# A change to a kernel

A Trainium2 kernel in raw Bass. Each change is traced through the code before it is run; then its result is given, and at the end why.

## The inputs

From the reference program:

~~~python
kernel_name = 'mk_conv_seq_d2_conv_nchw192_r2_618e9b'
~~~

The reference program's inputs, by name, type and shape:

~~~text
x: float32 [4, 96, 32, 32]
L0_conv_gamma: float32 [96]
L0_conv_beta: float32 [96]
L0_conv_W_in: float32 [96, 384]
L0_conv_conv_w: float32 [192, 4]
L0_conv_conv_b: float32 [192]
L0_conv_W_xproj: float32 [192, 38]
L0_conv_W_dt: float32 [6, 192]
L0_conv_b_dt: float32 [192]
L0_conv_A_log: float32 [192, 16]
L0_conv_D: float32 [192]
L0_conv_W_out: float32 [192, 96]
L1_conv_bn_gamma: float32 [96]
L1_conv_bn_beta: float32 [96]
L1_conv_qkv_w: float32 [288, 96]
L1_conv_qkv_b: float32 [288]
L1_conv_dm_w: float32 [49, 32, 7, 7]
L1_conv_dm_b: float32 [49]
L1_conv_rel_bias: float32 [49, 6]
L1_conv_proj_w: float32 [96, 96]
L1_conv_proj_b: float32 [96]
L1_conv_c1_w: float32 [384, 96]
L1_conv_c1_b: float32 [384]
L1_conv_c2_w: float32 [96, 384]
L1_conv_c2_b: float32 [96]
~~~

## The kernel

This version passes the check below. Parts that the changes do not touch are left out, as marked.

~~~python
from contextlib import ExitStack
import concourse.bass as bass
from concourse import mybir
import numpy as np
F32 = mybir.dt.float32
BF16 = mybir.dt.bfloat16
ALU = mybir.AluOpType
ACT = mybir.ActivationFunctionType
AX = mybir.AxisListType
B, C, H, W = 4, 96, 32, 32
L = H * W
HALF = L // 2
E_IN, N_ST, RANK, TAPS = 192, 16, 6, 4
PAD = TAPS - 1
E_LO, E_HI = 128, E_IN - 128
PAIR_ROWS = E_HI
LN_EPS = 1e-5
A_RING, H_RING, HC_RING, C_RING, SUM_LAG = 3, 3, 4, 4, 3
ROWS = 3 * 2 * N_ST + RANK
LOADS = [4, 7, 12, 8]
HEADS, HD, WIN = 6, 16, 7
K2 = WIN * WIN
R = WIN // 2
HP = H + 2 * R
V_ROW = HD * HP
IMAGES = B * HEADS
PAIRS = IMAGES // 2
TILES = IMAGES // 4
X4_ROWS = H + 4
X4_RING = 6
G_BANKS = 4
BN_EPS = 1e-5
BN_VAR, BN_DONE = 2 * B + 1, 2 * B + 7
L1_LOADS = [7, 12]
DVE_ROWS = (5, 5, 5, 5, 5, 4)
DVE_MLP = {(4, 4): ((0, 0),), (5, 0): ((0, 8),), (5, 1): ((1, 0),), (5, 2): ((1, 8), (2, 0)), (5, 3): ((2, 8),)}
LAST_TILE = [(HEADS * b + HEADS - 1) // 4 for b in range(B)]
def scan_order(ap, direction):
    return ap if direction == 0 else ap[:, ::-1]
def cols(th, n=HALF):
    return slice(th * n, (th + 1) * n)
TILE_ORDER = [("L", 0, 0), ("L", 1, 0), ("H", 0, 0), ("L", 0, 1), ("L", 1, 1), ("H", 0, 1),
              ("L", 2, 0), ("H", 1, 0), ("L", 3, 0), ("L", 2, 1), ("H", 1, 1), ("L", 3, 1)]
N_TILES = len(TILE_ORDER)
UNITS = N_TILES * N_ST
XR_SLOT = (0, 1, 2, 3, 4, 5, 3, 6, 0, 4, 1, 5)
XR_TILES = 7
STEPS = {"conv": TAPS, "xp": 2}
FIRST = [("cen", 0), ("var", 0), ("cen", 1), ("var", 1), ("conv", 0), ("conv", 2), ("xp", 0, 0), ("dt", 0),
         ("conv", 1)]
PLAN = [
# ... lines 52 to 68 left out
LAST = [("out", 5, 3, 0), ("out", 5, 3, 1)]
JOBS = [f + (th,) for f in FIRST for th in range(2)] + [p[1:] for p in PLAN] + LAST
DONE_AT = {p[1:]: p[0] + STEPS.get(p[1], 1) for p in PLAN}
CONVS = [j[1] for j in JOBS if j[0] == "conv" and j[2] == 0]
SEQS = [j[1:3] for j in JOBS if j[0] == "xp" and j[3] == 0]
SKIP_AT = (42, 60, 75, 142, 158, 171)
def group_tiles(g):
    return 6 * (g // 3) + g % 3, 6 * (g // 3) + g % 3 + 3
def tile_rows(t, b):
    return slice(0, E_LO) if TILE_ORDER[t][0] == "L" else slice(E_HI * (b % 2), E_HI * (b % 2) + E_HI)
def seq_slot(b, d):
    return 2 * (b % 2) + d
def tile_seqs(t):
    kind, i, d = TILE_ORDER[t]
    return [(i, d)] if kind == "L" else [(2 * i, d), (2 * i + 1, d)]
def tile_of(kind, i, d):
    return TILE_ORDER.index((kind, i, d))
def mamba(nc, t, x1, c_d):
    with ExitStack() as ctx:
        def sb(name, shape, dt=F32):
            return ctx.enter_context(nc.sbuf_tensor(name, shape, dt))
        def ps(name, shape):
            return ctx.enter_context(nc.psum_tensor(name, shape, F32))
        def sem(name):
            return ctx.enter_context(nc.semaphore(name))
# ... lines 94 to 130 left out
        left_dve = sem("left_dve")
# ... lines 132 to 142 left out
        soft = sem("soft")
# ... lines 144 to 156 left out
        def J(*job):
            return JOBS.index(job) + 1
        def bank(*job):
            return f_ps[:, J(*job) % 2, :]
        def left(eng, n):
            same = [j for j in JOBS[:n] if (j[0] == "out") == (JOBS[n - 1][0] == "out")]
            eng.wait_ge(left_dve if JOBS[n - 1][0] == "out" else left_act, len(same))
        def xr_of(t):
            return xr[:, XR_SLOT[t], :]
        def kind_of(t):
            return 0 if TILE_ORDER[t][0] == "L" else 1
        @block.sync
        def _(sp):
            def both(column, name):
                return [(column[:, 0:1], t[name][0:E_LO]), (column[0:E_HI, 1:2], t[name][E_LO:E_IN]),
                        (column[E_HI:128, 1:2], t[name][E_LO:E_IN])]
            groups = [
                [(x1[:, 0, :], t["x"][0]), (center[:, :, :], t["center"]), (norm[:, 0:1], t["gamma"]),
                 (norm[:, 1:2], t["beta"])],
                [(x1[:, 1, :], t["x"][1]),
                 (conv_w_rows.rearrange("p j e -> p (j e)"), t["conv_w"].to_broadcast([C, TAPS * E_IN])),
                 (w_in, t["W_in"][:, 0:E_IN]), (w_z[:, :], t["W_in"][:, E_IN:])] + both(conv_b, "conv_b"),
                [(w_x[:, 0, :], t["W_xproj"][0:E_LO]), (w_x[0:E_HI, 1, :], t["W_xproj"][E_LO:E_IN]),
                 (w_x[E_HI:128, 1, :], t["W_xproj"][E_LO:E_IN]), (w_dt[ROWS - RANK:ROWS, :], t["W_dt"]),
                 (pick_f, t["pick"]), (ident[:, :], t["ident"]), (a_neg[:, 0, :], t["A_log"][0:E_LO]),
                 (a_neg[0:E_HI, 1, :], t["A_log"][E_LO:E_IN]), (a_neg[E_HI:128, 1, :], t["A_log"][E_LO:E_IN])] +
                both(b_dt, "b_dt"),
                [(w_out[:, 0, :], t["W_out"][0:E_LO]), (w_out[0:E_HI, 1, :], t["W_out"][E_LO:E_IN]),
                 (w_out[E_HI:128, 1, :], t["W_out"][E_LO:E_IN])] + both(d_skip, "D") +
                [(x1[:, b, :], t["x"][b]) for b in (2, 3)],
            ]
            assert [len(g) for g in groups] == LOADS
            for group, done in zip(groups, loaded):
                for dst, src in group:
                    sp.dma_start(dst, src).then_inc(done, 16)
            for k in range(UNITS):
                tile, n = divmod(k, N_ST)
                if n == 0:
                    for b, d in tile_seqs(tile):
                        sp.wait_ge(c_stored[seq_slot(b, d)], 16 * (b // 2 + 1))
                if k >= C_RING:
                    sp.wait_ge(hc_done, k - C_RING + 1)
                kind, i, d = TILE_ORDER[tile]
                if kind == "L":
                    sp.dma_start(c_rep[:, k % C_RING, :], c_d[2 * i + d, n:n + 1, :].to_broadcast([128, L]))\
                        .then_inc(c_in[k % C_RING], 16)
                else:
                    for part in range(2):
                        sp.dma_start(c_rep[E_HI * part:E_HI * part + E_HI, k % C_RING, :],
                                     c_d[2 * (2 * i + part) + d, n:n + 1, :].to_broadcast([E_HI, L]))\
                            .then_inc(c_in[k % C_RING], 16)
        def c_loads(k):
            return sum(len(tile_seqs(i // N_ST)) for i in range(k % C_RING, k + 1, C_RING))
        @block.tensor
        def _(pe):
            def free(n):
                if n > 2:
                    left(pe, n - 2)
            def norm_job(name, b, th):
                n = J(name, b, th)
                free(n)
                if name == "cen":
                    pe.matmul(bank(name, b, th)[0:C, :], center[:, 0, :], x1[:, b, cols(th)], start=True,
                              stop=True).then_inc(job_done, 1)
                else:
                    pe.wait_ge(squared, 2 * b + th + 1)
                    pe.matmul(bank(name, b, th)[0:C, :], center[:, 1, :], var[:, cols(th)], start=True,
                              stop=True).then_inc(job_done, 1)
            def conv_job(tile, th, j):
# ... lines 226 to 228 left out
                if j == 0:
                    free(J("conv", tile, th))
                    pe.wait_ge(normalised, (i if kind == "L" else 2 * i + 1) + 1)
                if kind == "L":
                    mm = pe.matmul(out, w_taps[:, j, 0:E_LO], xn[:, i, s:s + HALF], start=(j == 0),
# ... lines 234 to 238 left out
                if j == TAPS - 1:
                    mm.then_inc(job_done, 1)
            def xp_job(b, d, th, part):
                out = bank("xp", b, d, th)[0:ROWS, :]
# ... lines 243 to 252 left out
            def dt_job(tile, th):
                n = J("dt", tile, th)
                free(n)
                rank = slice(ROWS - RANK, ROWS)
                for b, d in tile_seqs(tile):
                    left(pe, J("xp", b, d, 1))
                    w = w_dt[rank, 0:E_LO] if kind_of(tile) == 0 else w_dt[rank, E_LO:E_IN]
                    mm = pe.matmul(bank("dt", tile, th)[tile_rows(tile, b), :], w,
                                   dbc[rank, seq_slot(b, d), cols(th)], start=True, stop=True)
                mm.then_inc(job_done, 1)
            def z_job(g, th):
                n = J("z", g, th)
                free(n)
                tile = group_tiles(g)[0]
                for b, _ in tile_seqs(tile):
                    w = w_z[:, 0:E_LO] if kind_of(tile) == 0 else w_z[:, E_LO:E_IN]
                    mm = pe.matmul(bank("z", g, th)[tile_rows(tile, b), :], w,
                                   xn[:, b, PAD + th * HALF:PAD + th * HALF + HALF], start=True, stop=True)
                mm.then_inc(job_done, 1)
            def out_job(g, b, th):
                n = J("out", g, b, th)
                free(n)
                tile = group_tiles(g)[0]
                rows = tile_rows(tile, b)
                pe.wait_ge(gated, g + 1)
                pe.matmul(bank("out", g, b, th)[0:C, :], w_out[rows, kind_of(tile), :], y[rows, g % 3, cols(th)],
                          start=True, stop=True).then_inc(job_done, 1)
# ... lines 280 to 360 left out
        def _(act):
            def leave(job, out, src, func=ACT.Identity, **kw):
                act.wait_ge(job_done, J(*job))
                nc.scalar.activation(out, src, func, **kw).then_inc(left_act, 1)
            def xi(b, s):
                return xn[:, b, PAD + s.start:PAD + s.stop]
            def center_left(b, th):
                if b >= 1:
                    act.wait_ge(inverse, b)
                leave(("cen", b, th), xi(b, cols(th)), bank("cen", b, th)[0:C, :])
                left(act, J("cen", b, th))
                if b >= 1:
                    act.wait_ge(scaled, b)
                nc.scalar.activation(var[:, cols(th)], xi(b, cols(th)), ACT.Square).then_inc(squared, 1)
            def variance_left(b, th):
                leave(("var", b, th), var[:, cols(th)], bank("var", b, th)[0:C, :], ACT.Ln, bias=norm[:, 2:3])
                if th == 1:
                    left(act, J("var", b, 1))
                    nc.scalar.activation(var[:, :], var[:, :], ACT.Exp, scale=-0.5).then_inc(inverse, 1)
            def affine(b):
                act.wait_ge(scaled, b + 1)
                nc.scalar.activation(xi(b, cols(0, L)), xi(b, cols(0, L)), ACT.Identity, scale=norm[:, 0:1],
                                     bias=norm[:, 1:2]).then_inc(normalised, 1)
# ... lines 384 to 396 left out
            def silu(tile):
                left(act, J("conv", tile, 1))
                nc.scalar.activation(xr_of(tile), xr_of(tile), ACT.Silu).then_inc(xr_ready, 1)
# ... lines 400 to 412 left out
            def middle(b, d):
                slot, i = seq_slot(b, d), SEQS.index((b, d))
                act.wait_ge(st_rest, i + 1)
                if i:
                    act.wait_ge(st_done, i)
                nc.scalar.activation(st[64:96, slot, :], dbc[64:96, slot, :], ACT.Copy).then_inc(st_mid, 1)
                nc.scalar.activation(mid[0:32, :], dbc[0:32, slot, :], ACT.Copy).then_inc(st_mid, 1)
# ... lines 420 to 431 left out
            def softplus(tile):
                left(act, J("dt", tile, 1))
                nc.scalar.activation(t3[:, :], t3[:, :], ACT.Exp, scale=-1.0).then_inc(soft_act, 1)
                act.wait_ge(soft_act, 2 * tile + 1)
                nc.scalar.activation(t4[:, :], t3[:, :], ACT.Ln, bias=1.0).then_inc(soft_act, 1)
            def z_left(g, th):
                if g and th == 0:
                    act.wait_ge(gated, g)
                leave(("z", g, th), z[:, cols(th)], bank("z", g, th))
                if th == 1:
                    left(act, J("z", g, 1))
                    nc.scalar.activation(z[:, :], z[:, :], ACT.Silu).then_inc(z_ready, 1)
# ... lines 444 to 466 left out
            def decay(k):
                if k >= UNITS:
                    return
                tile, n = divmod(k, N_ST)
                if n == 0:
                    act.wait_ge(soft, 5 * tile + 4)
                if k >= A_RING:
                    act.wait_ge(scanned, k - A_RING + 1)
                nc.scalar.activation(a[:, k % A_RING, :], dt[:, tile % 2, :], ACT.Exp,
                                     scale=a_neg[:, kind_of(tile), n:n + 1]).then_inc(exp_done, 1)
            def copy_y(k):
                tile, n = divmod(k - SUM_LAG, N_ST)
                if n == 0 and 0 < tile <= N_TILES and TILE_ORDER[tile - 1][2] == 0:
                    g = 3 * ((tile - 1) // 6) + (tile - 1) % 3
                    act.wait_ge(summed, N_ST * tile)
                    if g >= 3:
                        for b, _ in tile_seqs(group_tiles(g - 3)[0]):
                            act.wait_ge(job_done, J("out", g - 3, b, 1))
                    nc.scalar.activation(y[:, g % 3, :], y_ps[:, :], ACT.Copy).then_inc(y_copied, 1)
            act.wait_ge(loaded[0], 16 * LOADS[0])
            act.wait_ge(set_up, 1)
# ... lines 488 to 520 left out
            for k in range(UNITS):
                copy_y(k)
                decay(k + 2)
                front(k)
        def scale_norm(engine, eng, b):
            eng.wait_ge(inverse, b + 1)
            engine.tensor_tensor(xn[:, b, PAD:PAD + L], xn[:, b, PAD:PAD + L], var[:, :], ALU.mult)\
                .then_inc(scaled, 1)
        def rest(engine, eng, i):
            b, d = SEQS[i]
            slot = seq_slot(b, d)
            eng.wait_ge(st_high, i + 1)
            eng.wait_ge(c_stored[slot], 16 * (b // 2 + 1))
            engine.tensor_tensor(dbc[0:96, slot, :], dbc[0:96, slot, :], st[:, slot, :], ALU.subtract)\
                .then_inc(st_rest, 1)
        def lowest(engine, eng, i):
            slot = seq_slot(*SEQS[i])
            eng.wait_ge(st_mid, 2 * i + 2)
            engine.tensor_tensor(st[0:32, slot, :], dbc[0:32, slot, :], mid[0:32, :], ALU.subtract)\
                .then_inc(st_done, 1)
        def soft_one(engine, eng, tile):
            eng.wait_ge(soft_act, 2 * tile + 2)
            if tile >= 2:
                eng.wait_ge(bu_done, N_ST * (tile - 1))
            engine.tensor_scalar(u[:, tile % 2, :], t3[:, :], 1.0, 1.0, ALU.add, ALU.subtract).then_inc(soft, 1)
        def soft_lost(engine, eng, tile):
            eng.wait_ge(soft, 5 * tile + 1)
            engine.tensor_tensor(t4[:, :], t4[:, :], u[:, tile % 2, :], ALU.subtract).then_inc(soft, 1)
        def soft_more(engine, eng, tile):
            eng.wait_ge(soft, 5 * tile + 2)
            engine.tensor_tensor(t4[:, :], t4[:, :], t3[:, :], ALU.add).then_inc(soft, 1)
        def soft_sum(engine, eng, tile):
            eng.wait_ge(soft, 5 * tile + 3)
            engine.tensor_tensor(dt[:, tile % 2, :], dt[:, tile % 2, :], t4[:, :], ALU.add).then_inc(soft, 1)
        def dt_times_x(engine, eng, tile):
            eng.wait_ge(soft, 5 * tile + 4)
            eng.wait_ge(xr_ready, CONVS.index(tile) + 1)
            engine.tensor_tensor(u[:, tile % 2, :], dt[:, tile % 2, :], xr_of(tile), ALU.mult).then_inc(soft, 1)
        @block.gpsimd
        def _(pool):
            def skip(g):
                f, r = group_tiles(g)
                pool.wait_ge(soft, 5 * (r + 1))
                nc.gpsimd.tensor_tensor(xr_of(f), xr_of(f), xr_of(r), ALU.add).then_inc(skip_sum, 1)
            def front(k):
                for at, name, *job in PLAN:
                    done = DONE_AT[(name, *job)]
                    if name == "xp" and job[2] == 1:
                        if done + 1 == k:
                            rest(nc.gpsimd, pool, SEQS.index(tuple(job[0:2])))
                        if done + 2 == k:
                            lowest(nc.gpsimd, pool, SEQS.index(tuple(job[0:2])))
                    if name == "dt" and job[1] == 1:
                        if done + 1 == k:
                            soft_one(nc.gpsimd, pool, job[0])
                        if done + 2 == k:
                            soft_lost(nc.gpsimd, pool, job[0])
                        if done + 3 == k:
                            soft_more(nc.gpsimd, pool, job[0])
                        if done + 4 == k:
                            soft_sum(nc.gpsimd, pool, job[0])
                        if done + 5 == k:
                            dt_times_x(nc.gpsimd, pool, job[0])
                    if name == "var" and job[1] == 1 and done + 1 == k:
                        scale_norm(nc.gpsimd, pool, job[0])
                if k in SKIP_AT:
                    skip(SKIP_AT.index(k))
            def read_out(k):
                pool.wait_ge(scanned, k + 1)
                pool.wait_ge(c_in[k % C_RING], 16 * c_loads(k))
                if k >= HC_RING:
                    pool.wait_ge(summed, k - HC_RING + 1)
                nc.gpsimd.tensor_tensor(hc[:, k % HC_RING, :], h[:, k % H_RING, :], c_rep[:, k % C_RING, :],
                                        ALU.mult).then_inc(hc_done, 1)
            for k in range(UNITS):
                read_out(k)
                front(k)
        @block.vector
        def _(dve):
            def add_out(g, b, th):
                dve.wait_ge(job_done, J("out", g, b, th))
                nc.vector.scalar_tensor_tensor(out=x1[:, b, cols(th)], in0=bank("out", g, b, th)[0:C, :], scalar=0.5,
                                               in1=x1[:, b, cols(th)], op0=ALU.mult, op1=ALU.add)\
                    .then_inc(left_dve, 1)
            def gate(g):
                f, r = group_tiles(g)
                kind = kind_of(f)
                dve.wait_ge(summed, N_ST * (r + 1))
                dve.wait_ge(skip_sum, g + 1)
                nc.vector.scalar_tensor_tensor(out=y_ps[:, :], in0=xr_of(f), scalar=d_skip[:, kind:kind + 1],
                                               in1=y_ps[:, :], op0=ALU.mult, op1=ALU.add).then_inc(y_skip, 1)
                dve.wait_ge(y_skip, g + 1)
                dve.wait_ge(z_ready, g + 1)
                nc.vector.tensor_tensor(y[:, g % 3, :], y_ps[:, :], z[:, :], ALU.mult).then_inc(gated, 1)
            def times_b(k):
                tile, n = divmod(k, N_ST)
                if n == 0:
                    dve.wait_ge(soft, 5 * (tile + 1))
                dve.wait_ge(spread, k + 1)
                nc.vector.tensor_tensor(bu[:, k % 2, :], bu[:, k % 2, :], u[:, tile % 2, :], ALU.mult)\
                    .then_inc(bu_done, 1)
            def scan(k):
                d = TILE_ORDER[k // N_ST][2]
                dve.wait_ge(exp_done, k + 1)
                dve.wait_ge(bu_done, k + 1)
                if k >= H_RING:
                    dve.wait_ge(hc_done, k - H_RING + 1)
                nc.vector.tensor_tensor_scan(
                    scan_order(h[:, k % H_RING, :], d), scan_order(a[:, k % A_RING, :], d),
                    scan_order(bu[:, k % 2, :], d), 0.0, ALU.mult, ALU.add).then_inc(scanned, 1)
            def front(k):
                for at, name, *job in PLAN:
                    if name == "out" and at == k:
                        add_out(*job)
                tile, n = divmod(k - SUM_LAG + 1, N_ST)
                if n == 0 and 0 < tile <= N_TILES and TILE_ORDER[tile - 1][2] == 1:
                    gate(3 * ((tile - 1) // 6) + (tile - 1) % 3)
# ... lines 638 to 652 left out
            dve.wait_ge(a_exp, 1)
            nc.vector.tensor_scalar(a_neg[:, :, :], a_neg[:, :, :], -1.0, None, ALU.mult).then_inc(set_up, 1)
            rest(nc.vector, dve, 0)
            soft_one(nc.vector, dve, 0)
# ... lines 657 to 670 left out
def attention(nc, t, x1, scratch):
    scores_d, v_d, o_d = scratch
    with ExitStack() as ctx:
        def sb(name, shape, dt=F32):
            return ctx.enter_context(nc.sbuf_tensor(name, shape, dt))
        def ps(name, shape):
            return ctx.enter_context(nc.psum_tensor(name, shape, F32))
        def sem(name):
            return ctx.enter_context(nc.semaphore(name))
# ... lines 680 to 698 left out
        x4 = sb("x4", [128, X4_RING, X4_ROWS, HP])
        sc = sb("sc", [128, 2, L])
        at = sb("at", [128, 2, K2, W])
        mx = sb("mx", [128, W])
        den = sb("den", [128, 2, W])
        vw = sb("vw", [128, 2, WIN, HD, HP])
        prod_v = sb("prod_v", [128, WIN, HD, W])
        prod_p = sb("prod_p", [128, WIN, HD, W])
        acc_v = sb("acc_v", [128, HD, W])
        acc_p = sb("acc_p", [128, HD, W])
        o_t = sb("o_t", [128, HD, W])
        o = sb("o", [C, L])
        up = sb("up", [128, 3, L])
        sc_ps = ps("sc_ps", [128, 2, 2, HALF])
        g_ps = ps("g_ps", [128, G_BANKS, HALF])
        loaded = [sem(f"l1_loaded{i}") for i in range(2)]
        padded = sem("padded")
# ... lines 716 to 718 left out
        job_done = sem("g_done")
        left_act = sem("left_act")
        left_dve = sem("left_dve")
        x4_in = [sem(f"x4_in{i}") for i in range(X4_RING // 2)]
        scored = sem("scored")
        sc_out = sem("sc_out")
# ... lines 725 to 727 left out
        at_in = [sem(f"at_in{i}") for i in range(2)]
        vw_in = [sem(f"vw_in{i}") for i in range(2)]
        soft = sem("soft")
        less = sem("less")
        exped = sem("exped")
        pv = sem("pv")
        pp = sem("pp")
        normed = sem("normed")
        o_stored = sem("o_stored")
        o_in = sem("o_in")
        out_s = sem("out_stored")
        block = ctx.enter_context(nc.Block())
        def pv_before(j):
            return sum(5 * n for n in DVE_ROWS[:j])
        def pp_before(j):
            return sum(5 * (WIN - n) - 1 for n in DVE_ROWS[:j])
        def job_list():
            seq = [("bias", m) for m in range(3)]
            for b in range(B):
                if b == 0:
                    seq += [("qkv", 0, i) for i in range(6)]
                for p in range(3 * b, 3 * b + 3):
                    if p == 3 * b and b + 1 < B:
                        seq += [("qkv", b + 1, i) for i in range(6)]
            seq += [("mlp", b, i) for b in range(B) for i in range(10)]
            return {name: n + 1 for n, name in enumerate(seq)}
        JOB = job_list()
        def by_dve(name):
            return name[0] == "bias" or name[0] == "mlp" and name[2] not in range(2, 8)
        def left(eng, name):
            mine = [n for n in JOB if by_dve(n) == by_dve(name)]
            eng.wait_ge(left_dve if by_dve(name) else left_act, mine.index(name) + 1)
        @block.sync
        def _(sp):
# ... lines 762 to 780 left out
                    .then_inc(sides, 16)
            def put_x4(p):
                b = p // 3
                if p % 3 == 0:
                    left(sp, ("qkv", b, 3))
                if p >= X4_RING // 2:
                    sp.wait_ge(scored, 2 * (p - X4_RING // 2) + 2)
                for i in range(2):
                    hd = 2 * (p % 3) + i
                    for j in range(4):
                        rows = X4_ROWS if j < 3 else H
                        sp.dma_start(x4[32 * j:32 * j + 32, (2 * p + i) % X4_RING, 0:rows, :],
                                     qk[32 * (hd % 4):32 * (hd % 4) + 32, hd // 4, b % 2, j:j + rows, :])\
                            .then_inc(x4_in[p % (X4_RING // 2)], 16)
            def store_v(b):
                left(sp, ("qkv", b, 5))
                for hd in range(HEADS):
                    sp.dma_start(v_d[HEADS * b + hd, R:R + H].rearrange("y c x -> c y x"),
                                 v[HD * hd:HD * hd + HD, b % 2, :, :]).then_inc(v_stored[b], 16)
            def load_tile(j):
                for i in range(2):
                    sp.wait_ge(sc_stored[i], 32 * (j + 1))
                if j >= 2:
                    sp.wait_ge(pv, pv_before(j - 1))
                    sp.wait_ge(pp, pp_before(j - 1))
                for i in range(4):
                    sp.dma_start(at[32 * i:32 * i + 32, j % 2, :, :],
                                 scores_d[4 * j + i].rearrange("k (y x) -> y k x", x=W)).then_inc(at_in[j % 2], 16)
                sp.wait_ge(sides, 32)
                for b in range(4 * j // HEADS, (4 * j + 3) // HEADS + 1):
# ... lines 811 to 816 left out
            def store_o(j):
                sp.wait_ge(normed, j + 1)
                for i in range(4):
                    sp.dma_start(o_d[4 * j + i].rearrange("c (y x) -> y c x", x=W), o_t[32 * i:32 * i + 32, :, :])\
                        .then_inc(o_stored, 16)
            def load_o(b):
                sp.wait_ge(o_stored, 64 * ((HEADS * b + HEADS - 1) // 4 + 1))
                if b:
                    sp.wait_ge(job_done, JOB["mlp", b - 1, 1])
                sp.dma_start(o[:, :], o_d[HEADS * b:HEADS * (b + 1)].rearrange("i c n -> (i c) n")).then_inc(o_in, 16)
# ... lines 827 to 852 left out
        def _(pe):
            def free(job):
                if job > G_BANKS:
                    left(pe, list(JOB)[job - G_BANKS - 1])
            def bank(job):
                return g_ps[:, job % G_BANKS, :]
            def qkv(b, i):
                n = JOB["qkv", b, i]
                free(n)
                m, th = i // 2, i % 2
                w = (slice(0, 128), slice(128, 192), slice(192, 288))[m]
                pe.matmul(bank(n)[0:w.stop - w.start, :], qkv_s[:, w], x1[:, b, cols(th)], start=True,
                          stop=True).then_inc(job_done, 1)
            def score(p):
                pe.wait_ge(x4_in[p % 3], 16 * 8 * (p // 3 + 1))
                for th in range(2):
                    if p >= 2:
                        pe.wait_ge(sc_out, 2 * (p - 2) + th + 1)
                    for dx in range(WIN):
                        for w, rows, y0 in ((w_up, 128, 0), (w_low, 96, 4)):
                            for i in range(2):
                                y = 16 * th + y0
                                mm = pe.matmul(sc_ps[64 * i:64 * i + 64, p % 2, th, :], w[:, dx, :],
                                               x4[0:rows, (2 * p + i) % X4_RING, y:y + 16, dx:dx + W],
                                               start=(dx == 0 and y0 == 0), stop=(dx == WIN - 1 and y0 == 4))
                    mm.then_inc(scored, 1)
            def mlp(b, i):
                n = JOB["mlp", b, i]
                free(n)
                if i < 2:
                    if i == 0:
                        pe.wait_ge(o_in, 16 * (b + 1))
                    pe.matmul(bank(n)[0:C, :], proj_w[:, :], o[:, cols(i)], start=True, stop=True)\
                        .then_inc(job_done, 1)
                elif i < 8:
                    m, th = (i - 2) % 3, (i - 2) // 3
                    left(pe, ("mlp", b, th))
                    pe.matmul(bank(n)[:, :], c1_w[:, 128 * m:128 * m + 128], x1[:, b, cols(th)], start=True,
                              stop=True).then_inc(job_done, 1)
                else:
                    th = i - 8
                    left(pe, ("mlp", b, 4 + 3 * th))
                    for m in range(3):
                        mm = pe.matmul(bank(n)[0:C, :], c2_w[:, m, :], up[:, m, cols(th)], start=(m == 0),
                                       stop=(m == 2))
                    mm.then_inc(job_done, 1)
            pe.wait_ge(loaded[0], 16 * L1_LOADS[0])
            pe.wait_ge(bn_step, BN_DONE)
            for m, w in enumerate((slice(0, 128), slice(128, 192), slice(192, 288))):
                n = JOB["bias", m]
                pe.matmul(bank(n)[0:w.stop - w.start, 0:1], qkv_w[:, w], bn_shift[:, :], start=True,
                          stop=True).then_inc(job_done, 1)
            for i in range(6):
                qkv(0, i)
            pe.wait_ge(loaded[1], 16 * L1_LOADS[1])
            for p in range(PAIRS):
                if p % 3 == 0 and p // 3 + 1 < B:
                    for i in range(6):
                        qkv(p // 3 + 1, i)
                score(p)
            for b in range(B):
                for i in range(10):
                    mlp(b, i)
        @block.scalar
        def _(act):
            def qkv(b, i):
                n = JOB["qkv", b, i]
                m, th = i // 2, i % 2
                act.wait_ge(job_done, n)
                y0 = 16 * th
                rows = (128, 64, C)[m]
                src = g_ps[0:rows, n % G_BANKS, :].rearrange("p (y x) -> p y x", x=W)
                if m < 2:
                    if b >= 2 and i == 0:
                        for s in x4_in:
                            act.wait_ge(s, 16 * 8 * (b - 1))
                    dst = qk[0:rows, m, b % 2, R + y0:R + y0 + 16, R:R + W]
                else:
                    if b >= 2 and th == 0:
                        act.wait_ge(v_stored[b - 2], 16 * HEADS)
                    dst = v[:, b % 2, y0:y0 + 16, R:R + W]
                nc.scalar.activation(dst, src, ACT.Identity, bias=qkv_bias[0:rows, m:m + 1],
                                     scale=qkv_scale[0:rows, m:m + 1]).then_inc(left_act, 1)
            def store_scores(p):
                if p == 0:
                    act.wait_ge(rel_ready, 1)
                for th in range(2):
                    act.wait_ge(scored, 2 * p + th + 1)
                    if p >= 2 and th == 0:
                        act.wait_ge(sc_stored[p % 2], 32 * (p // 2))
                    nc.scalar.activation(sc[:, p % 2, cols(th)], sc_ps[:, p % 2, th, :], ACT.Identity,
                                         bias=rel[:, p % 3:p % 3 + 1]).then_inc(sc_out, 1)
                act.wait_ge(sc_out, 2 * p + 2)
                for i in range(2):
                    act.dma_start(scores_d[2 * p + i], sc[64 * i:64 * i + K2, p % 2, :]).then_inc(sc_stored[p % 2], 16)
            def exps(j):
                act.wait_ge(less, j + 1)
                nc.scalar.activation(at[:, j % 2], at[:, j % 2], ACT.Exp).then_inc(exped, 1)
            def mlp(b):
                for i in range(2, 8):
                    n = JOB["mlp", b, i]
                    m, th = (i - 2) % 3, (i - 2) // 3
                    act.wait_ge(job_done, n)
                    nc.scalar.activation(up[:, m, cols(th)], g_ps[:, n % G_BANKS, :], ACT.Gelu,
                                         bias=c1_b[:, m:m + 1]).then_inc(left_act, 1)
            act.wait_ge(bn_step, BN_VAR)
            nc.scalar.activation(bn_scale[:, :], bn_mv[:, 1:2], ACT.Sqrt, bias=bn[:, 2:3]).then_inc(bn_step, 1)
            act.wait_ge(left_dve, 3)
            act.wait_ge(zeroed, 1)
            for i in range(6):
                qkv(0, i)
            for p in range(PAIRS):
                if p % 3 == 0 and p // 3 + 1 < B:
                    for i in range(6):
                        qkv(p // 3 + 1, i)
                if p % 2 == 0 and p:
                    exps(p // 2 - 1)
                store_scores(p)
            exps(TILES - 1)
            for b in range(B):
                mlp(b)
        def product(engine, j, dy, prod):
            e = at[:, j % 2, WIN * dy:WIN * dy + WIN, :].unsqueeze(2).broadcast_to([128, WIN, HD, W])
            win = vw[:, j % 2, dy]
            shifted = bass.AP(win.tensor, win.offset, [list(win.ap[0]), [1, WIN], [HP, HD], [1, W]])
            return engine.tensor_tensor(prod[:, :, :, :], shifted, e, ALU.mult)
        def fold(engine, eng, s, base, prod, acc, first):
            for n, (lo, hi) in enumerate((((0, 3), (4, 7)), ((0, 2), (2, 4)))):
                eng.wait_ge(s, base + n)
                engine.tensor_tensor(prod[:, lo[0]:lo[1]], prod[:, lo[0]:lo[1]], prod[:, hi[0]:hi[1]],
                                     ALU.add).then_inc(s, 1)
            eng.wait_ge(s, base + 2)
            if first:
                engine.tensor_tensor(acc[:, :, :], prod[:, 0], prod[:, 1], ALU.add).then_inc(s, 1)
                return
            engine.tensor_tensor(prod[:, 0], prod[:, 0], prod[:, 1], ALU.add).then_inc(s, 1)
            eng.wait_ge(s, base + 3)
            engine.tensor_tensor(acc[:, :, :], acc[:, :, :], prod[:, 0], ALU.add).then_inc(s, 1)
        @block.gpsimd
        def _(pool):
            nc.gpsimd.memset(qk[:, :, :, :, :], 0.0)
            nc.gpsimd.memset(v[:, :, :, :], 0.0).then_inc(zeroed, 1)
            nc.gpsimd.memset(zeros[:, :], 0.0).then_inc(zeroed, 1)
            for j in range(TILES):
                pool.wait_ge(soft, 3 * j + 1)
                pool.wait_ge(at_in[j % 2], 64 * (j // 2 + 1))
                nc.gpsimd.tensor_tensor(at[:, j % 2], at[:, j % 2],
                                        mx[:, :].unsqueeze(1).broadcast_to([128, K2, W]),
                                        ALU.subtract).then_inc(less, 1)
                pool.wait_ge(exped, j + 1)
                pool.wait_ge(vw_in[j % 2], 64 * (j // 2 + 1))
                for n, dy in enumerate(range(DVE_ROWS[j], WIN)):
                    base = pp_before(j) + max(5 * n - 1, 0)
                    if n == 0 and j:
                        pool.wait_ge(normed, j)
                    if base:
                        pool.wait_ge(pp, base)
                    product(nc.gpsimd, j, dy, prod_p).then_inc(pp, 1)
                    fold(nc.gpsimd, pool, pp, base + 1, prod_p, acc_p, n == 0)
        @block.vector
        def _(dve):
            nc.vector.memset(w_up[:, :, :], 0.0)
# ... lines 1015 to 1025 left out
            dve.wait_ge(bn_step, BN_VAR + 2)
            nc.vector.tensor_tensor(bn_scale[:, :], bn_scale[:, :], bn[:, 0:1], ALU.mult).then_inc(bn_step, 1)
            dve.wait_ge(bn_step, BN_VAR + 3)
            nc.vector.tensor_tensor(bn_shift[:, :], bn_mv[:, 0:1], bn_scale[:, :], ALU.mult).then_inc(bn_step, 1)
            dve.wait_ge(bn_step, BN_VAR + 4)
            nc.vector.tensor_tensor(bn_shift[:, :], bn[:, 1:2], bn_shift[:, :], ALU.subtract).then_inc(bn_step, 1)
            nc.vector.tensor_scalar(qkv_s[:, :], qkv_w[:, :], bn_scale[:, 0:1], None, ALU.mult).then_inc(bn_step, 1)
            for m, rows in enumerate((128, 64, C)):
                n = JOB["bias", m]
                dve.wait_ge(job_done, n)
                nc.vector.scalar_tensor_tensor(out=qkv_bias[0:rows, m:m + 1], in0=g_ps[0:rows, n % G_BANKS, 0:1],
                                               scalar=qkv_b[0:rows, m:m + 1], in1=qkv_scale[0:rows, m:m + 1],
                                               op0=ALU.add, op1=ALU.mult).then_inc(left_dve, 1)
            dve.wait_ge(loaded[1], 16 * L1_LOADS[1])
            nc.vector.tensor_scalar(rel[:, :], rel[:, :], dm_b[:, 0:1], None, ALU.add).then_inc(rel_ready, 1)
            def mlp_out(b, i):
                n = JOB["mlp", b, i]
                bias = proj_b if i < 2 else c2_b
                dve.wait_ge(job_done, n)
                if i >= 8:
                    left(dve, ("mlp", b, i - 8))
                nc.vector.scalar_tensor_tensor(out=x1[:, b, cols(i % 2)], in0=g_ps[0:C, n % G_BANKS, :],
                                               scalar=bias[:, 0:1], in1=x1[:, b, cols(i % 2)],
                                               op0=ALU.add, op1=ALU.add).then_inc(left_dve, 1)
            def maximum(j):
                dve.wait_ge(at_in[j % 2], 64 * (j // 2 + 1))
                if j:
                    dve.wait_ge(less, j)
                nc.vector.tensor_reduce(mx[:, :], at[:, j % 2].rearrange("p k x -> p x k"), AX.X, ALU.max)\
                    .then_inc(soft, 1)
            def tile(j):
                dve.wait_ge(exped, j + 1)
                nc.vector.tensor_reduce(den[:, 0, :], at[:, j % 2].rearrange("p k x -> p x k"), AX.X, ALU.add)\
                    .then_inc(soft, 1)
                dve.wait_ge(soft, 3 * j + 2)
                nc.vector.reciprocal(den[:, 1, :], den[:, 0, :]).then_inc(soft, 1)
                dve.wait_ge(vw_in[j % 2], 64 * (j // 2 + 1))
                for n, dy in enumerate(range(DVE_ROWS[j])):
                    base = pv_before(j) + max(5 * n - 1, 0)
                    if n == DVE_ROWS[j] - 1 and j + 1 < TILES:
                        maximum(j + 1)
                    for m, i in DVE_MLP.get((j, n), ()):
                        mlp_out(m, i)
                        mlp_out(m, i + 1)
                    if base:
                        dve.wait_ge(pv, base)
                    product(nc.vector, j, dy, prod_v).then_inc(pv, 1)
                    fold(nc.vector, dve, pv, base + 1, prod_v, acc_v, n == 0)
                base = pv_before(j + 1) - 1
                dve.wait_ge(pv, base)
                dve.wait_ge(pp, pp_before(j + 1))
                nc.vector.tensor_tensor(acc_v[:, :, :], acc_v[:, :, :], acc_p[:, :, :], ALU.add).then_inc(pv, 1)
                dve.wait_ge(pv, base + 1)
                dve.wait_ge(soft, 3 * j + 3)
                if j:
                    dve.wait_ge(o_stored, 64 * j)
                nc.vector.tensor_tensor(o_t[:, :, :], acc_v[:, :, :],
                                        den[:, 1, :].unsqueeze(1).broadcast_to([128, HD, W]),
                                        ALU.mult).then_inc(normed, 1)
            maximum(0)
            for j in range(TILES):
                tile(j)
            for i in (0, 1, 8, 9):
                mlp_out(B - 1, i)
def program(nc, t):
    scratch = (nc.dram_tensor("scores_d", (IMAGES, K2, L), F32, kind="Internal").ap(),
               nc.dram_tensor("v_d", (IMAGES, HP, HD, HP), F32, kind="Internal").ap(),
               nc.dram_tensor("o_d", (IMAGES, HD, L), F32, kind="Internal").ap())
    with nc.sbuf_tensor("x1", [C, B, L], F32) as x1:
        mamba(nc, t, x1, nc.dram_tensor("c_d", (2 * B, N_ST, L), F32, kind="Internal").ap())
        attention(nc, t, x1, scratch)
def constants():
    center = np.stack([np.eye(C) - 1.0 / C, np.full((C, C), 1.0 / C)], 1)
    q_scale = np.ones((128, 3))
    q_scale[:, 0:2] = np.tile(np.repeat([HD ** -0.5, 1.0], HD), 4)[:, None]
    return {"center": center, "ident": np.eye(128), "pick": np.tile(np.eye(2 * N_ST, N_ST), (3, 1)),
            "qkv_scale": q_scale}
def kernel(**inputs):
# ... lines 1104 to 1106 left out
    def col(v):
        return v.reshape(-1, 1)
# ... lines 1109 to 1126 left out
    for name, v in arrays.items():
        v = np.ascontiguousarray(v)
        feed[f"in_{name}"] = v
        t[name] = nc.dram_tensor(f"in_{name}", v.shape, F32, kind="ExternalInput").ap()
    t["out"] = nc.dram_tensor("out_x", (B, C, L), F32, kind="ExternalOutput").ap()
# ... lines 1132 to 1135 left out
~~~

## The check

Each version is built for the chip and then run in the instruction-level simulator with its race detector on. The run must end, and the outputs must be finite and agree with the reference within bounds. A version can fail by a data race, a semaphore race, a deadlock, NaN or inf, wrong values, a read of memory that it has not written, or a refusal by the build. The simulator fills memory that was never written with NaN and refuses most reads of bytes that still belong to an earlier tile.

## Change 1, to the kernel above

~~~diff
--- before.py
+++ after.py
@@ -28,12 +28,12 @@
 TILES = IMAGES // 4
 X4_ROWS = H + 4
 X4_RING = 6
-G_BANKS = 4
+G_BANKS = 2
 BN_EPS = 1e-5
 BN_VAR, BN_DONE = 2 * B + 1, 2 * B + 7
 L1_LOADS = [7, 12]
-DVE_ROWS = (5, 5, 5, 5, 5, 4)
-DVE_MLP = {(4, 4): ((0, 0),), (5, 0): ((0, 8),), (5, 1): ((1, 0),), (5, 2): ((1, 8), (2, 0)), (5, 3): ((2, 8),)}
+DVE_ROWS = (4, 4, 4, 4, 4, 4)
+DVE_MLP = {(4, 7): ((0, 0),), (5, 0): ((0, 8),), (5, 1): ((1, 0),), (5, 2): ((1, 8),), (5, 3): ((2, 0),), (5, 7): ((2, 8),)}
 LAST_TILE = [(HEADS * b + HEADS - 1) // 4 for b in range(B)]
 def scan_order(ap, direction):
     return ap if direction == 0 else ap[:, ::-1]
@@ -699,17 +699,19 @@
         x4 = sb("x4", [128, X4_RING, X4_ROWS, HP])
         sc = sb("sc", [128, 2, L])
         at = sb("at", [128, 2, K2, W])
-        mx = sb("mx", [128, W])
         den = sb("den", [128, 2, W])
         vw = sb("vw", [128, 2, WIN, HD, HP])
         prod_v = sb("prod_v", [128, WIN, HD, W])
         prod_p = sb("prod_p", [128, WIN, HD, W])
-        acc_v = sb("acc_v", [128, HD, W])
         acc_p = sb("acc_p", [128, HD, W])
         o_t = sb("o_t", [128, HD, W])
         o = sb("o", [C, L])
         up = sb("up", [128, 3, L])
-        sc_ps = ps("sc_ps", [128, 2, 2, HALF])
+        sc_ps = ps("sc_ps", [128, 2, HALF])
+        e_ps = ps("e_ps", [128, 3 * HALF])
+        acc_ps = ps("acc_ps", [128, HALF])
+        mx = e_ps[:, 3 * HALF - W:]
+        acc_v = acc_ps.rearrange("p (c x) -> p c x", x=W)
         g_ps = ps("g_ps", [128, G_BANKS, HALF])
         loaded = [sem(f"l1_loaded{i}") for i in range(2)]
         padded = sem("padded")
@@ -730,6 +732,7 @@
         soft = sem("soft")
         less = sem("less")
         exped = sem("exped")
+        e_copied = sem("e_copied")
         pv = sem("pv")
         pp = sem("pp")
         normed = sem("normed")
@@ -738,7 +741,11 @@
         out_s = sem("out_stored")
         block = ctx.enter_context(nc.Block())
         def pv_before(j):
-            return sum(5 * n for n in DVE_ROWS[:j])
+            return sum(8 * n for n in DVE_ROWS[:j])
+        def row_start(j, r):
+            return pv_before(j) + max(8 * r - 1, 0)
+        def e_rows(lo, hi):
+            return e_ps[:, WIN * W * lo:WIN * W * hi].rearrange("p (k x) -> p k x", x=W)
         def pp_before(j):
             return sum(5 * (WIN - n) - 1 for n in DVE_ROWS[:j])
         def job_list():
@@ -781,8 +788,8 @@
                     .then_inc(sides, 16)
             def put_x4(p):
                 b = p // 3
-                if p % 3 == 0:
-                    left(sp, ("qkv", b, 3))
+                if p % 3 != 1:
+                    left(sp, ("qkv", b, 1 if p % 3 == 0 else 3))
                 if p >= X4_RING // 2:
                     sp.wait_ge(scored, 2 * (p - X4_RING // 2) + 2)
                 for i in range(2):
@@ -866,13 +873,13 @@
             def score(p):
                 pe.wait_ge(x4_in[p % 3], 16 * 8 * (p // 3 + 1))
                 for th in range(2):
-                    if p >= 2:
-                        pe.wait_ge(sc_out, 2 * (p - 2) + th + 1)
+                    if p >= 1:
+                        pe.wait_ge(sc_out, 2 * (p - 1) + th + 1)
                     for dx in range(WIN):
                         for w, rows, y0 in ((w_up, 128, 0), (w_low, 96, 4)):
                             for i in range(2):
                                 y = 16 * th + y0
-                                mm = pe.matmul(sc_ps[64 * i:64 * i + 64, p % 2, th, :], w[:, dx, :],
+                                mm = pe.matmul(sc_ps[64 * i:64 * i + 64, th, :], w[:, dx, :],
                                                x4[0:rows, (2 * p + i) % X4_RING, y:y + 16, dx:dx + W],
                                                start=(dx == 0 and y0 == 0), stop=(dx == WIN - 1 and y0 == 4))
                     mm.then_inc(scored, 1)
@@ -900,16 +907,17 @@
             pe.wait_ge(bn_step, BN_DONE)
             for m, w in enumerate((slice(0, 128), slice(128, 192), slice(192, 288))):
                 n = JOB["bias", m]
+                free(n)
                 pe.matmul(bank(n)[0:w.stop - w.start, 0:1], qkv_w[:, w], bn_shift[:, :], start=True,
                           stop=True).then_inc(job_done, 1)
             for i in range(6):
                 qkv(0, i)
             pe.wait_ge(loaded[1], 16 * L1_LOADS[1])
             for p in range(PAIRS):
+                score(p)
                 if p % 3 == 0 and p // 3 + 1 < B:
                     for i in range(6):
                         qkv(p // 3 + 1, i)
-                score(p)
             for b in range(B):
                 for i in range(10):
                     mlp(b, i)
@@ -940,14 +948,21 @@
                     act.wait_ge(scored, 2 * p + th + 1)
                     if p >= 2 and th == 0:
                         act.wait_ge(sc_stored[p % 2], 32 * (p // 2))
-                    nc.scalar.activation(sc[:, p % 2, cols(th)], sc_ps[:, p % 2, th, :], ACT.Identity,
+                    nc.scalar.activation(sc[:, p % 2, cols(th)], sc_ps[:, th, :], ACT.Identity,
                                          bias=rel[:, p % 3:p % 3 + 1]).then_inc(sc_out, 1)
+                    if p % 2 == 0 and p and th == 0:
+                        exps(p // 2 - 1)
                 act.wait_ge(sc_out, 2 * p + 2)
                 for i in range(2):
                     act.dma_start(scores_d[2 * p + i], sc[64 * i:64 * i + K2, p % 2, :]).then_inc(sc_stored[p % 2], 16)
             def exps(j):
                 act.wait_ge(less, j + 1)
                 nc.scalar.activation(at[:, j % 2], at[:, j % 2], ACT.Exp).then_inc(exped, 1)
+                act.wait_ge(exped, j + 1)
+                if j:
+                    act.wait_ge(pv, row_start(j - 1, DVE_ROWS[j - 1] - 1) + 1)
+                nc.scalar.activation(e_rows(0, DVE_ROWS[j]), at[:, j % 2, 0:WIN * DVE_ROWS[j], :], ACT.Copy)\
+                    .then_inc(e_copied, 1)
             def mlp(b):
                 for i in range(2, 8):
                     n = JOB["mlp", b, i]
@@ -962,43 +977,41 @@
             for i in range(6):
                 qkv(0, i)
             for p in range(PAIRS):
+                store_scores(p)
                 if p % 3 == 0 and p // 3 + 1 < B:
                     for i in range(6):
                         qkv(p // 3 + 1, i)
-                if p % 2 == 0 and p:
-                    exps(p // 2 - 1)
-                store_scores(p)
             exps(TILES - 1)
             for b in range(B):
                 mlp(b)
-        def product(engine, j, dy, prod):
-            e = at[:, j % 2, WIN * dy:WIN * dy + WIN, :].unsqueeze(2).broadcast_to([128, WIN, HD, W])
+        def product(engine, j, dy, e, prod):
             win = vw[:, j % 2, dy]
             shifted = bass.AP(win.tensor, win.offset, [list(win.ap[0]), [1, WIN], [HP, HD], [1, W]])
-            return engine.tensor_tensor(prod[:, :, :, :], shifted, e, ALU.mult)
-        def fold(engine, eng, s, base, prod, acc, first):
+            return engine.tensor_tensor(prod[:, :, :, :], shifted,
+                                        e.unsqueeze(2).broadcast_to([128, WIN, HD, W]), ALU.mult)
+        def fold_p(pool, base, first):
             for n, (lo, hi) in enumerate((((0, 3), (4, 7)), ((0, 2), (2, 4)))):
-                eng.wait_ge(s, base + n)
-                engine.tensor_tensor(prod[:, lo[0]:lo[1]], prod[:, lo[0]:lo[1]], prod[:, hi[0]:hi[1]],
-                                     ALU.add).then_inc(s, 1)
-            eng.wait_ge(s, base + 2)
+                pool.wait_ge(pp, base + n)
+                nc.gpsimd.tensor_tensor(prod_p[:, lo[0]:lo[1]], prod_p[:, lo[0]:lo[1]], prod_p[:, hi[0]:hi[1]],
+                                        ALU.add).then_inc(pp, 1)
+            pool.wait_ge(pp, base + 2)
             if first:
-                engine.tensor_tensor(acc[:, :, :], prod[:, 0], prod[:, 1], ALU.add).then_inc(s, 1)
+                nc.gpsimd.tensor_tensor(acc_p[:, :, :], prod_p[:, 0], prod_p[:, 1], ALU.add).then_inc(pp, 1)
                 return
-            engine.tensor_tensor(prod[:, 0], prod[:, 0], prod[:, 1], ALU.add).then_inc(s, 1)
-            eng.wait_ge(s, base + 3)
-            engine.tensor_tensor(acc[:, :, :], acc[:, :, :], prod[:, 0], ALU.add).then_inc(s, 1)
+            nc.gpsimd.tensor_tensor(prod_p[:, 0], prod_p[:, 0], prod_p[:, 1], ALU.add).then_inc(pp, 1)
+            pool.wait_ge(pp, base + 3)
+            nc.gpsimd.tensor_tensor(acc_p[:, :, :], acc_p[:, :, :], prod_p[:, 0], ALU.add).then_inc(pp, 1)
+        def sum_v(dve, base, first):
+            for n in range(1 if first else 0, WIN):
+                dve.wait_ge(pv, base + n - (1 if first else 0))
+                nc.vector.tensor_tensor(acc_v, prod_v[:, 0] if first and n == 1 else acc_v, prod_v[:, n],
+                                        ALU.add).then_inc(pv, 1)
         @block.gpsimd
         def _(pool):
             nc.gpsimd.memset(qk[:, :, :, :, :], 0.0)
             nc.gpsimd.memset(v[:, :, :, :], 0.0).then_inc(zeroed, 1)
             nc.gpsimd.memset(zeros[:, :], 0.0).then_inc(zeroed, 1)
             for j in range(TILES):
-                pool.wait_ge(soft, 3 * j + 1)
-                pool.wait_ge(at_in[j % 2], 64 * (j // 2 + 1))
-                nc.gpsimd.tensor_tensor(at[:, j % 2], at[:, j % 2],
-                                        mx[:, :].unsqueeze(1).broadcast_to([128, K2, W]),
-                                        ALU.subtract).then_inc(less, 1)
                 pool.wait_ge(exped, j + 1)
                 pool.wait_ge(vw_in[j % 2], 64 * (j // 2 + 1))
                 for n, dy in enumerate(range(DVE_ROWS[j], WIN)):
@@ -1007,8 +1020,8 @@
                         pool.wait_ge(normed, j)
                     if base:
                         pool.wait_ge(pp, base)
-                    product(nc.gpsimd, j, dy, prod_p).then_inc(pp, 1)
-                    fold(nc.gpsimd, pool, pp, base + 1, prod_p, acc_p, n == 0)
+                    product(nc.gpsimd, j, dy, at[:, j % 2, WIN * dy:WIN * dy + WIN, :], prod_p).then_inc(pp, 1)
+                    fold_p(pool, base + 1, n == 0)
         @block.vector
         def _(dve):
             nc.vector.memset(w_up[:, :, :], 0.0)
@@ -1051,8 +1064,11 @@
                 dve.wait_ge(at_in[j % 2], 64 * (j // 2 + 1))
                 if j:
                     dve.wait_ge(less, j)
-                nc.vector.tensor_reduce(mx[:, :], at[:, j % 2].rearrange("p k x -> p x k"), AX.X, ALU.max)\
+                nc.vector.tensor_reduce(mx, at[:, j % 2].rearrange("p k x -> p x k"), AX.X, ALU.max)\
                     .then_inc(soft, 1)
+                dve.wait_ge(soft, 3 * j + 1)
+                nc.vector.tensor_tensor(at[:, j % 2], at[:, j % 2], mx.unsqueeze(1).broadcast_to([128, K2, W]),
+                                        ALU.subtract).then_inc(less, 1)
             def tile(j):
                 dve.wait_ge(exped, j + 1)
                 nc.vector.tensor_reduce(den[:, 0, :], at[:, j % 2].rearrange("p k x -> p x k"), AX.X, ALU.add)\
@@ -1060,31 +1076,35 @@
                 dve.wait_ge(soft, 3 * j + 2)
                 nc.vector.reciprocal(den[:, 1, :], den[:, 0, :]).then_inc(soft, 1)
                 dve.wait_ge(vw_in[j % 2], 64 * (j // 2 + 1))
-                for n, dy in enumerate(range(DVE_ROWS[j])):
-                    base = pv_before(j) + max(5 * n - 1, 0)
-                    if n == DVE_ROWS[j] - 1 and j + 1 < TILES:
-                        maximum(j + 1)
-                    for m, i in DVE_MLP.get((j, n), ()):
+                dve.wait_ge(e_copied, j + 1)
+                for dy in range(DVE_ROWS[j]):
+                    base = row_start(j, dy)
+                    for m, i in DVE_MLP.get((j, dy), ()):
                         mlp_out(m, i)
                         mlp_out(m, i + 1)
                     if base:
                         dve.wait_ge(pv, base)
-                    product(nc.vector, j, dy, prod_v).then_inc(pv, 1)
-                    fold(nc.vector, dve, pv, base + 1, prod_v, acc_v, n == 0)
+                    product(nc.vector, j, dy, e_rows(dy, dy + 1), prod_v).then_inc(pv, 1)
+                    sum_v(dve, base + 1, dy == 0)
                 base = pv_before(j + 1) - 1
                 dve.wait_ge(pv, base)
                 dve.wait_ge(pp, pp_before(j + 1))
-                nc.vector.tensor_tensor(acc_v[:, :, :], acc_v[:, :, :], acc_p[:, :, :], ALU.add).then_inc(pv, 1)
+                nc.vector.tensor_tensor(acc_v, acc_v, acc_p[:, :, :], ALU.add).then_inc(pv, 1)
                 dve.wait_ge(pv, base + 1)
                 dve.wait_ge(soft, 3 * j + 3)
                 if j:
                     dve.wait_ge(o_stored, 64 * j)
-                nc.vector.tensor_tensor(o_t[:, :, :], acc_v[:, :, :],
+                nc.vector.tensor_tensor(o_t[:, :, :], acc_v,
                                         den[:, 1, :].unsqueeze(1).broadcast_to([128, HD, W]),
                                         ALU.mult).then_inc(normed, 1)
             maximum(0)
             for j in range(TILES):
                 tile(j)
+                for m, i in DVE_MLP.get((j, WIN), ()):
+                    mlp_out(m, i)
+                    mlp_out(m, i + 1)
+                if j + 1 < TILES:
+                    maximum(j + 1)
             for i in (0, 1, 8, 9):
                 mlp_out(B - 1, i)
 def program(nc, t):
~~~

### Trace

1. Hunks in order, attention phase only.
- `G_BANKS` 4 to 2. `DVE_ROWS` becomes all 4, and `DVE_MLP` is re-keyed with key 7 as "after the tile".
- `mx` and `acc_v` move to PSUM. `sc_ps` shrinks to `[128, 2, HALF]`. `e_ps` and `acc_ps` are new.
- Semaphore `e_copied` is new. `pv_before` uses 8 per row. `row_start` and `e_rows` are new.
- `put_x4` waits on qkv job 1 or 3 by `p % 3`.
- `score` waits on `sc_out` of pair p-1. `free(n)` is added to the bias jobs. `score(p)` now precedes the qkv jobs.
- ACT: `exps` moves between the two halves of an even pair, and gains a copy of exponentials to `e_ps`. qkv follows `store_scores`.
- `product` takes `e`. `fold` becomes `fold_p` and `sum_v`.
- Pool loses the subtraction of `mx`, with its `soft` and `at_in` waits.
- DVE gains that subtraction, waits on `e_copied`, and runs `maximum(j + 1)` after `tile(j)`.

2. PSUM space. `sc_ps` is 2 banks, `e_ps` 1536 fp32 is 3, `acc_ps` 512 fp32 is 1 and `g_ps` is 2. The sum is 8 banks of 2 KiB, 16 KiB exactly. Every tensor is a whole number of banks, so each starts on a bank boundary. `e_rows(0, 4)` covers columns 0 to 895, banks 0 and 1 of `e_ps`. `mx` is columns 1504 to 1535, bank 2. It fits exactly.

3. Operand legality. The Trainium skill's PSUM page allows VectorE one tensor input from PSUM and wants 4-byte writes. `product` reads `vw` (SBUF) and `e` (PSUM). `sum_v` reads `acc_v` and `prod_v`, with two SBUF inputs only on the first add. The combine reads `acc_v` and `acc_p`, the normalisation `acc_v` and `den`, the subtraction `at` and `mx`. Each has at most one PSUM input, all F32. Pool's product is given `at[...]`, and `fold_p` touches only `prod_p` and `acc_p`, so no Pool operand is in PSUM. Matmul outputs stay within one bank.

4. Do the `pv` counts fit? Row 0: product makes 1, then n=1..6 wait for 1..6 and end at 7. `row_start(0, 1)` = 7. Row 1: product 8, seven adds waiting 8..14, ending at 15 = `row_start(0, 2)`. Row 3 ends at 31. The combine waits for 31 and makes 32 = `pv_before(1)`. Tile 5 begins at 160 and ends at 192. In `sum_v` each add waits for the preceding one, so the same-engine read-after-write on `acc_v` has its semaphore. For Pool, a tile takes 4+5+5 = 14, and `pp_before` gives 5*3-1 = 14. Counts agree.

5. Can ACT write `e_ps` while DVE reads the same banks? Copy j waits `pv >= row_start(j - 1, 3) + 1`; for j=1 that is 24, the completion of the last product of tile 0. DVE reads row 0 only after `e_copied >= j + 1`. `mx` and `acc_v` sit in banks touched by DVE alone, so a whole-bank conflict with ACT does not arise. The copy reads `at` after `exped >= j + 1`, which closes ACT's own read-after-write. The column 448 to 671 read of row 2 crosses two banks, both held by the same waits.

6. `mx` and `at`. `maximum(j)` makes `soft` 3j+1 (1, 4, ..., 16), then the subtraction waits 3j+1 and increments `less`. `tile(j)` adds 3j+2 and 3j+3, so moving `maximum(j + 1)` after the tile keeps the numbering. Overwriting `mx` waits `less >= j`. Pool's removed waits on `soft` and `at_in` are implied by `exped`, since exp waits `less`, made after DVE's `at_in` wait. `load_tile(j)` reloads the slot after `pv_before(j - 1)`: 32 for j=2. That lies behind tile 0's sum, `e_copied` and the last DVE product; Pool's readers are covered by `pp_before(j - 1)` = 14.

7. Two g banks. Job n waits for the departure of n-2. Bias 3 uses bank 1, after `left_dve >= 1`. qkv(0,0) is job 4, bank 0, waiting for bias job 2; job 6 waits for job 4 on ACT. mlp(0,0) is job 28 and waits for 26. mlp(0,8) waits for mlp(0,6) and for `left(..., 4)`. mlp(1,0) waits for mlp(0,8), which DVE handles at (5,0), before (1,0) at (5,1). PE and ACT issue the jobs in the order of `JOB`.

8. Score banks. `score(p)` half th waits `sc_out >= 2p-2+th+1`: pair 1 half 0 waits for 1, pair 11 half 1 for 22. ACT reads the bank of half 1 while PE may write the bank of half 0, which is another bank. The two heads in one bank cover partitions 0-63 and 64-127, different quadrants, so their start flags do not clear each other.

9. Is `qk` complete for the lighter `put_x4` waits? p%3=0 and 1 use heads 0 to 3, so `hd // 4` = 0, produced by qkv i=0,1; SP waits for i=1 first. p%3=2 uses heads 4 and 5, index 1, produced by i=2,3; it waits for 3. Overwriting `qk` for b=2 waits 128 on all `x4_in`, for b=3 it waits 256; those DMAs belong to pairs 0-2 and 3-5. Complete data in each case.

10. Does the new order close a cycle? At p=2, ACT does half 0 and then `exps(0)`, needing `load_tile(0)` and so pairs 0 and 1 stored: both precede. `score(3)` half 1 now needs `sc_out` 6, after `exps(0)`. `exps(j)` needs `maximum(j)`, hence `tile(j - 1)`, whose normalisation needs `store_o(j - 2)`. So SP must issue `store_o(j - 2)` before `load_tile(j + 1)`, and `load_tile(0)` before `put_x4(6)`. SP's main loop is left out; no printed line contradicts this, and both are natural positions, but it stays unproved. ACT's `pv` wait in `exps(j)` is already met once `less >= j + 1`.

11. MLP placement. After `tile(4)`, DVE waits for mlp(0,0). PE reaches it after `score(11)`, which needs `exps(4)`, whose `less` 5 precedes tile 4. `load_o(0)` needs tiles 0 and 1 only. At (5,0), mlp(0,8) needs ACT's Gelu, after `exps(5)`, which follows `maximum(5)`, already issued. (5,3) needs `load_o(2)`, tiles 0 to 4. (2,8) comes after tile 5 and needs no output of it. b=3 is handled last, when all six tiles are normalised. All departures occur once: 0,1,8,9 for each b, in `JOB` order.

12. `acc_p` is overwritten only after `normed >= j`. `acc_v` is overwritten by DVE after its own earlier read in a strictly FIFO queue, behind further waited operations of `maximum` and `product`. `exps` is defined later in the same function but before any call, so the name resolves.

13. Forecast. No race, count mismatch or illegal operand appears. The riskiest new access is ACT's write of `e_ps` against DVE's products, closed by `act.wait_ge(pv, row_start(j - 1, DVE_ROWS[j - 1] - 1) + 1)`. The remaining risk is a cycle through SP's unprinted order. The forecast is a pass.

Verdict before the run: it passes the check (chance of passing: 83 in 100).

### Result

The version passed the check. It also gave the right result on a Trainium2 chip.

## Why change 1 passed

A near version failed with a data race:

~~~text
PsumBankConflict: PSUM bank conflict (core 0): DVE READ(g_ps) and the earlier PE WRITE(g_ps) both use PSUM bank 7, partitions 0-31, and nothing orders them: the earlier instruction is PE instruction #1151 and engine DVE is only synchronized with PE instructions through #1149.
Prior Instruction I-5738 :  PE Matmult out=[dt.float32@g_ps_set+512:[[1024, 96], [1, 1]]] in=[dt.float32@bn_shift_set:[[1, 96], [1, 1]], dt.float32@qkv_w_set+192:[[288, 96], [1, 96]]] start_tensor_calc=True stop_tensor_calc=True tile_size=(128, 128) tile_position=(0, 0)  update:S[g_done]++1
[cut]
~~~

From that version to this one:

~~~diff
--- before.py
+++ after.py
@@ -908,4 +908,5 @@
             for m, w in enumerate((slice(0, 128), slice(128, 192), slice(192, 288))):
                 n = JOB["bias", m]
+                free(n)
                 pe.matmul(bank(n)[0:w.stop - w.start, 0:1], qkv_w[:, w], bn_shift[:, :], start=True,
                           stop=True).then_inc(job_done, 1)
~~~

The place most exposed is the start of `g_ps`, now two banks. `bank(job)` is `job % G_BANKS`, so the bias jobs 1, 2, 3 use banks 1, 0, 1. DVE reads job 1 after `dve.wait_ge(job_done, n)` with n = 1, which says nothing about job 3. The added `free(n)` makes PE wait for `left_dve >= 1`, the completed read of job 1, before job 3.

The near version lacks that line. Its message names a DVE read of `g_ps` and PE #1151, writing `g_ps_set+512` (bank 7) from `qkv_w_set+192`: the third bias matmul. DVE is synchronized only through #1149, likely job 1. That the read is job 1's is likely too, since the message does not print it; job 3 also overwrites the column 0 that job 1's read takes.

With `G_BANKS = 4` the three jobs had banks 1, 2, 3, so no wait was needed. From job 4 on, `qkv` and `mlp` already call `free(n)`.

The deciding rule is in the message: two engines on one bank and partitions need an order. The Trainium skill's PSUM page states it per bank and 32-partition quadrant and calls a collision a hardware error. The near version on a chip: not run.

`e_ps` holds through the `pv` and `e_copied` waits.

The trace in hindsight. The decisive step is step 7: "Bias 3 uses bank 1, after `left_dve >= 1`" closes the exact pair the near version left open, though step 13 ranked the `e_ps` write as riskier. Recounted and matching: `row_start(0, 3) + 1` = 24, `pv_before(1)` = 32, `pp_before(1)` = 14, mlp(0,0) = job 28, eight banks in all.



Step 10 rested on SP's left-out main loop and called its order natural; the pass settles that no cycle arises there.

To carry over. When a ring of PSUM banks shrinks, list every job from the first one and check that each reuse waits for the previous reader, including start-up jobs that needed no wait while the ring was larger than their number.
